# Edge-conditioned graph convolution, then graph attention with feed-forward and row normalisation

A Trainium2 kernel in raw Bass, and a series of changes to it. Each change is traced through the code, then its result is given.

The kernel runs one program per engine, and named semaphores order them. A boot part builds identity matrices, block weights, edge bases and segment masks. After it, the work goes through loops of `NB` blocks with up to `NJ` node or edge units each: a convolution phase, phases named C, B and D and, after a segment softmax, a final attention phase. The pool engine gathers and scatters rows by indirect DMA, the tensor engine transposes and multiplies into the PSUM banks `T`, `C` and `V`, the scalar engine evacuates banks and applies functions, and the vector engine does reductions, scans and normalisation. Each bank family has a ready and a done semaphore; the class `Uses` turns the running use number into a wait value, with `CREDIT` added to the done counts so that the first uses can start. Segment sums and maxima that cross partitions are joined by transposing tails, scanning them as a row and transposing the carries back.

## The inputs

The reference program's inputs, by name, type and shape:

~~~text
x: float32 [100000, 32]
src: int32 [50000]
dst: int32 [50000]
edge_attr_2: float32 [50000, 2]
L0_gnn_weight: float32 [9, 32, 32]
L0_gnn_root_w: float32 [32, 32]
L0_gnn_root_b: float32 [32]
L1_gnn_W_gat: float32 [32, 256]
L1_gnn_att_src: float32 [8, 32]
L1_gnn_att_dst: float32 [8, 32]
L1_gnn_bias_gat: float32 [32]
L1_gnn_w1: float32 [32, 128]
L1_gnn_b1: float32 [128]
L1_gnn_w2: float32 [128, 32]
L1_gnn_b2: float32 [32]
L1_gnn_g1: float32 [32]
L1_gnn_be1: float32 [32]
L1_gnn_g2: float32 [32]
L1_gnn_be2: float32 [32]
~~~

## The kernel

This version passes the check below. Parts that the changes do not touch are left out, as marked.

~~~python
import concourse.bass as bass
from concourse import mybir
from concourse.alu_op_type import AluOpType as ALU
from contextlib import ExitStack
F32 = mybir.dt.float32
I32 = mybir.dt.int32
ACT = mybir.ActivationFunctionType
AX = mybir.AxisListType
N, E, F, H, HID, KS = 100000, 50000, 32, 8, 128, 9
P = 125
TN = N // P
NB, NJ, CE = 5, 5, 16
SE = NJ * CE
TE = NB * SE
NC = NB * NJ
W = CE * F
G = CE // 4
GF = 4 * F
WT = G * P
EPS = 1e-5
SLOPE = 0.2
DMAS = 16 * CE
N_BOOT = 6 * 4 + 2 + 2 + 2 + 3
UNITS = {"C": 4, "B": 3, "D": 3}
FIRST = {"C": 0, "B": 20, "D": 35}
OUT_DONE = [NB * 32 + 16 * NB * sum(j < n for n in UNITS.values()) for j in range(NJ)]
CREDIT = 4
class Uses:
    def __init__(self, depth=1):
        self.depth, self.base, self.n = depth, 0, 0
    def next(self):
        self.at = self.base + self.n
        self.room = self.at + CREDIT - min(self.n, self.depth - 1)
        bank = self.n % self.depth
        self.n += 1
        return self.at, bank
    def loop(self, b, per):
        self.first = self.base + self.n
        self.base, self.n = self.first + b * per, 0
    def end(self, times, per):
        assert self.n == per, (self.n, per)
        self.base, self.n = self.first + times * per, 0
    def restart(self):
        self.base, self.n = self.base + self.n, 0
DIFF_T = (0, 3, 0, 3, 0)
NORMED = (2, 0)
HE = (0, 3, 4, 0, 3)
def waves(name, before):
    out = []
    for w in range(NJ if name else 2):
        wave = {}
        for part, lag in (("n3", 2), ("n2", 1), ("n1", 0), ("e2", 1), ("e1", 0)):
            back = w < lag
            phase, j = (before, w - lag + NJ) if back else (name, w - lag)
            if phase and (phase != "C" if part[0] == "e" else j < UNITS[phase]):
                wave[part] = (phase, j, back)
        out.append(wave)
    return out
PER = {name: dict(t=3 * n + (name != "C") * NJ * (3 if name == "B" else 2), c=3 * n + (name != "C") * NJ * 2, f=4 * n,
                  n=3 * n + (name != "C") * NJ, steps=4 * n + {"C": 2 * NJ, "B": 3 * NJ, "D": 3 * NJ + 1}[name])
       for name, n in UNITS.items()}
LOADED = [NB * 16 * (1 + sum(j < n for n in UNITS.values())) for j in range(NJ)]
def gnn_program(nc, x, src, dst, edge_attr, w0, root_w, root_b, w_gat, att_src, att_dst, bias_gat,
                w1, b1, w2, b2, g1, be1, g2, be2, out):
    x1_table = nc.dram_tensor("x1_table", [N + E, F], F32, kind="Internal").ap()
    x1_plain = nc.dram_tensor("x1_plain", [P, TN * F], F32, kind="Internal").ap()
    x1_dst = nc.dram_tensor("x1_dst", [NC, P, W], F32, kind="Internal").ap()
    base_dst = nc.dram_tensor("base_dst", [NC, P, W], F32, kind="Internal").ap()
# ... lines 69 to 73 left out
    with ExitStack() as ctx:
        sb = lambda name, shape, dt=F32: ctx.enter_context(nc.sbuf_tensor(name, shape, dt))
        ps = lambda name: ctx.enter_context(nc.psum_tensor(name, [128, 512], F32))
        sem = lambda name: ctx.enter_context(nc.semaphore(name))
# ... lines 78 to 81 left out
        self_logit = region1[:, H * TE:2 * H * TE]
        denom = region1[:, 2 * H * TE:3 * H * TE]
        masked = region1[:, 3 * H * TE:4 * H * TE]
        weighted = region1[:, 3 * H * TE:3 * H * TE + 2048]
        basis = region2[:, 0:TE * KS]
        products = region2[:, TE * KS:TE * KS + 2 * KS * GF]
        w0_bd = region2[:, TE * KS + 2 * KS * GF:TE * KS + 3 * KS * GF]
        attr = region1[:, 0:800]
        hats = region1[:, 800:3200]
        row_f = region1[0:33, 3200:3200 + 2 * NB * P]
        row_s = region1[0:1, 4500:4500 + 2 * NB * P]
        whole = region1[0:33, 5800:5800 + NB * P]
        row_i = region1[0:1, 6500:6500 + 2 * NB * P].bitcast(I32)
# ... lines 95 to 134 left out
        T = [ps(f"T{i}") for i in range(2)]
        C = [ps(f"C{i}") for i in range(2)]
        V = [ps(f"V{i}") for i in range(4)]
        VE = [V[0], V[1], C[1], T[1]]
        edges_in = sem("edges_in"); ends_in = sem("ends_in")
        boot_dma = sem("boot_dma"); boot_pool = sem("boot_pool"); boot_dve = sem("boot_dve")
        boot_pe = sem("boot_pe")
        ring_dma = [sem(f"ring_dma{j}") for j in range(NJ)]
        index_in = [sem(f"index_in{j}") for j in range(NJ)]
        ring_used = sem("ring_used")
        ring_saved = [sem(f"ring_saved{j}") for j in range(NJ)]
        ring_filled = sem("ring_filled")
        nodes_in = [sem(f"nodes_in{j}") for j in range(NJ)]
# ... lines 148 to 151 left out
        nodes_out = [sem(f"nodes_out{j}") for j in range(NJ)]
        spare_zero = sem("spare_zero")
        t_ready = sem("t_ready"); t_done = sem("t_done")
        c_ready = sem("c_ready"); c_done = sem("c_done")
        v_ready = sem("v_ready"); v_done = sem("v_done")
        f_ready = sem("f_ready"); f_done = sem("f_done")
        sq_ready = sem("sq_ready"); std_ready = sem("std_ready")
        var_ready = sem("var_ready")
        dve_step = sem("dve_step")
        tails_ready = sem("tails_ready")
        carry_ready = sem("carry_ready")
        exp_ready = sem("exp_ready")
        cleared = sem("cleared")
        exp_in = sem("exp_in")
        softmax_done = sem("softmax_done")
        sum_ready = sem("sum_ready")
        row_ready = sem("row_ready")
        stage_ready = sem("stage_ready")
        msgs_done = sem("msgs_done")
        block = ctx.enter_context(nc.Block())
        unit = lambda t, k: t[0:P, k, :]
        @block.sync
        def _(sp):
            n = [0]
            def load(to, frm, done=None, **kw):
                sp.dma_start(to, frm, **kw).then_inc(done or boot_dma, 16)
                n[0] += done is None
            def index_load(of, b, j, done):
                if done is not None:
                    sp.wait_ge(ring_dma[j], done)
                rows = of.rearrange("(b p j s) -> b p j s", b=NB, p=P, j=NJ)
                sp.dma_start(index[0:P, j, :], rows[b, :, j, :] if isinstance(b, int) else rows[bass.ds(b, 1), :, j, :]).then_inc(index_in[j], 16)
            for j in range(NJ):
                index_load(src, 0, j, None)
            load(dst_i[0:P, :].rearrange("p (b s) -> p b s", b=NB), edge_slots(dst), edges_in)
            load(attr[0:P, :].rearrange("p (b s) -> p b s", b=NB), edge_attr.rearrange("(b p s) a -> p b (s a)", b=NB, p=P), edges_in)
            for j in range(NJ):
                sp.dma_start(nodes[0:P, j, :], x_rows[:, j * 2 * W:(j + 1) * 2 * W]).then_inc(nodes_in[j], 16)
            sp.wait_ge(boot_dve, 1)
            ends = dst.rearrange("(c s) -> s c", s=SE)
            load(row_i[0:1, 0:NB * P], ends[0:1, :], ends_in, allow_slow_non_contiguous=True)
# ... lines 193 to 216 left out
            def a_chunk(b, j, more):
# ... lines 218 to 222 left out
                for to in (x1_rows, x1_plain):
                    sp.dma_start(to[:, bass.ds(c * 2 * W, 2 * W)], nodes[0:P, j, :]).then_inc(nodes_out[j], 16)
                if more:
                    sp.wait_ge(nodes_out[j], (b + 1) * 32)
                    sp.dma_start(nodes[0:P, j, :], x_rows[:, bass.ds((c + NJ) * 2 * W, 2 * W)]).then_inc(nodes_in[j], 16)
            sp.wait_ge(boot_dve, 2)
            with sp.Fori(0, NB - 1) as b:
                for j in range(NJ):
# ... lines 231 to 235 left out
            def node_load(u, i):
                sp.dma_start(nodes[0:P, i, 0:W], x1_plain[:, bass.ds(u * W, W)]).then_inc(nodes_in[i], 16)
            def node_store(u, i, ready):
                sp.wait_ge(nodes_ready, ready)
                sp.dma_start(out_rows[:, bass.ds(u * W, W)], nodes[0:P, i, 0:W]).then_inc(nodes_out[i], 16)
# ... lines 241 to 306 left out
        def _(pool):
            pool.memset(ident[:, :], 0.0).then_inc(boot_pe, 1)
            pool.memset(w0_bd[:, :], 0.0).then_inc(boot_pool, 1)
            pool.memset(root_bd[:, :], 0.0).then_inc(boot_pool, 1)
            pool.memset(w1_q[:, :, :], 0.0).then_inc(boot_pool, 1)
            pool.wait_ge(boot_pe, 1)
            pool.affine_select(out=ident[:, :], in_=ident[:, :], compare_op=ALU.not_equal, fill=1.0, base=0,
                               pattern=[[-1, 128]], channel_multiplier=1).then_inc(boot_pool, 1)
            pool.wait_ge(boot_pool, 4)
            pool.affine_select(out=ident_bias[:, :], in_=ident[:, :], compare_op=ALU.is_gt, fill=1.0, base=P,
                               pattern=[[0, 128]], channel_multiplier=-1).then_inc(boot_pool, 1)
            pool.iota(scatter_to[:, :], pattern=[[P * SE, NB], [1, SE]], base=N, channel_multiplier=SE).then_inc(boot_pool, 1)
            def gather(table, j):
                pool.sem_inc(cleared, 1)
                for s in range(CE):
                    pool.indirect_dma_start(
                        out=ring[0:P, j, s * F:(s + 1) * F], out_offset=None, in_=table[:, :],
                        in_offset=bass.IndirectOffsetOnAxis(ap=index[0:P, j, s:s + 1], axis=0)).then_inc(ring_dma[j], 16)
            with pool.Fori(0, NB) as b:
                for j in range(NJ):
                    pool.wait_ge(index_in[j], 16 * (b + 1))
                    pool.wait_ge(ring_used, b * NJ + j + 1)
                    gather(x, j)
            for j in range(NJ):
                pool.wait_ge(nodes_out[j], NB * 32)
            pool.wait_ge(spare_zero, NC * 16)
            with pool.Fori(0, NB) as b:
                for j in range(NJ):
                    pool.wait_ge(ring_filled, b * NJ + j + 1)
# ... lines 336 to 342 left out
            def b_block(b):
                for j in range(NJ):
                    pool.wait_ge(index_in[j], 16 * NB + 16 * (b + 1))
                    pool.wait_ge(ring_used, NC + b * NJ + j + 1)
                    if not isinstance(b, int):
                        pool.wait_ge(ring_saved[j], 32 * b)
                    gather(x1_table, j)
            b_block(0)
            with pool.Fori(1, NB) as b:
                b_block(b)
            with pool.Fori(0, NB) as b:
                for j in range(NJ):
                    pool.wait_ge(index_in[j], 16 * NB * 2 + 16 * (b + 1))
                    pool.wait_ge(ring_used, 2 * NC + b * NJ + j + 1)
                    pool.wait_ge(ring_saved[j], 32 * NB)
                    gather(x1_table, j)
            for j in range(NJ):
                pool.wait_ge(nodes_out[j], OUT_DONE[j])
            last_row = pool.to_reg(N - 1)
            with pool.Fori(0, NB) as b:
                for j in range(NJ):
                    pool.wait_ge(ring_filled, NC + b * NJ + j + 1)
                    pool.sem_inc(cleared, 1)
                    for s in range(CE):
                        pool.indirect_dma_start(
                            out=out[:, :], out_offset=bass.IndirectOffsetOnAxis(ap=index_out[0:P, j, s:s + 1], axis=0),
                            in_=ring[0:P, j, s * F:(s + 1) * F], in_offset=None,
                            bounds_check=last_row, oob_is_err=False).then_inc(ring_dma[j], 16)
        @block.tensor
        def _(pe):
            tq, cq, vq, fq = Uses(2), Uses(2), Uses(4), Uses(4)
            mm = nc.tensor.matmul
            pe.sem_inc(ring_used, NJ)
            def transpose(rows):
                at, bank = tq.next()
                pe.wait_ge(t_done, tq.room)
                for g in range(G):
                    i = nc.tensor.transpose(T[bank][:, g * P:(g + 1) * P], rows[:, g * GF:(g + 1) * GF], ident[0:P, 0:P])
                    i.then_inc(t_ready, 1) if g == G - 1 else None
                return at
            def product(cols_T, right, n=GF, bias=None, t_at=None, frees=None):
                at, bank = cq.next()
                pe.wait_ge(c_done, cq.room)
# ... lines 386 to 394 left out
                i.then_inc(c_ready, 1)
                return at
            pe.wait_ge(boot_pool, 6)
            pe.wait_ge(boot_dve, 2)
            for m in range(2):
                for q, (lo, hi) in enumerate(((0, 4 * P), (4 * P, NB * P))):
                    to = V[1][0:33, m * 128:m * 128 + P] if q else V[2 * m][0:33, 0:4 * P]
                    mm(to, ones[0:1, 0:33], row_s[0:1, m * NB * P + lo:m * NB * P + hi],
                       start=True, stop=True).then_inc(boot_pe, 1)
            pe.wait_ge(boot_dma, 16 * N_BOOT)
            nc.tensor.transpose(V[3][:, 256:256 + GF], root_bd[:, :], ident[:, :]).then_inc(boot_pe, 1)
            pe.wait_ge(t_done, CREDIT)
            def hidden(nT, quarters=range(4)):
                for t in quarters:
                    at, bank = fq.next()
                    pe.wait_ge(f_done, fq.room)
                    mm(V[4 - fq.depth + bank][:, 0:WT], w1_q[:, t, :], nT, start=True, stop=True).then_inc(f_ready, 1)
            def back(nT):
                at, bank = cq.next()
# ... lines 414 to 434 left out
            def values(j, g, pieces):
                for q in pieces:
                    at, bank = vq.next()
                    pe.wait_ge(v_done, vq.room)
                    mm(V[bank][0:P, 0:3 * GF], hT[:, HE[j], g * P:(g + 1) * P], w0_bd[:, q * 3 * GF:(q + 1) * 3 * GF],
                       start=True, stop=True).then_inc(v_ready, 1)
# ... lines 441 to 480 left out
                centred(2, t)
                weigh(3, 1, 2)
                if jh is not None:
                    st_t["h0"] = h[0]
            def a_block(b, first, last=False):
                for w in range(2 if last else NJ):
                    if first and w == 1:
                        pe.wait_ge(boot_dve, 4)
                    a_wave(None if last else w, None if first and w == 0 or last and w == 1 else (w - 1) % NJ,
                           None if first and w < 2 else (w - 2) % NJ, b)
            tq.restart(); cq.restart()
            a_block(0, True)
            tq.restart(); cq.restart(); vq.restart()
            lag_t, lags = tq.base - st_t["h0"], {k: cq.base - at for k, at in st.items()}
# ... lines 495 to 503 left out
            for half in (0, 1):
                pe.wait_ge((tails_ready, carry_ready)[half], 1)
                for bb in range(NB):
                    at, bank = tq.next()
                    pe.wait_ge(t_done, tq.room)
                    if half == 0:
                        nc.tensor.transpose(T[bank][0:F + 1, 0:P], tails[0:P, bb * (F + 1):(bb + 1) * (F + 1)], ident[0:P, 0:P]).then_inc(t_ready, 1)
                    else:
                        nc.tensor.transpose(T[bank][0:P, 0:F + 1], a_carry[:, bb * P:(bb + 1) * P], ident[0:F + 1, 0:F + 1]).then_inc(t_ready, 1)
            def wave_products(wave, loaded, gathered):
                t = {}
# ... lines 515 to 543 left out
                if "e1" in wave:
                    st["e1"] = product(xT[:, 0, :], center[:, :], t_at=t["e1"], frees=ring_used)
            pe.wait_ge(v_done, 12 * NC + CREDIT)
            loads = [NB * 16] * NJ
            def wave_block(name, before, b):
# ... lines 549 to 571 left out
            for m in (1, 2):
                pe.wait_ge(tails_ready, m + 1)
                for k in range(0, 2 * NB, 4):
                    at, bank = tq.next()
# ... lines 576 to 580 left out
                pe.wait_ge(t_done, tq.room)
                pe.wait_ge(carry_ready, m + 1)
                for i in range(2 * NB):
                    tr = nc.tensor.transpose(T[bank][0:P, i * H:(i + 1) * H], s_carry[i // NB][:, (i % NB) * P:(i % NB + 1) * P], ident[0:H, 0:H])
# ... lines 585 to 589 left out
            def x_rows(j, c):
                pe.wait_ge(stage_ready, c + 1)
                st["x"] = transpose(stage[0:P, :])
            def x_values(j, g):
                if g == 0:
                    pe.wait_ge(t_done, st["x"] + 1 + CREDIT)
                for q in range(2):
                    at, bank = vq.next()
                    pe.wait_ge(v_done, vq.room)
                    mm(VE[bank][0:P, :], hT[:, DIFF_T[j], g * P:(g + 1) * P], gat_bd[:, q * 512:(q + 1) * 512],
                       start=True, stop=True).then_inc(v_ready, 1)
            def e_block(x_block, y_block):
                x, y = x_block is not None, y_block is not None
                if x:
                    x_rows(0, x_block * NJ)
                for j in range(NJ):
                    y2 = y and j > 0
                    if y2:
                        pe.wait_ge(row_ready, y_block * NJ + j)
                        t = transpose(unit(hrow, NORMED[(j - 1) % 2]))
                    if x: x_values(j, 0)
                    if y2:
                        pe.wait_ge(t_done, t + 1 + CREDIT)
                        hidden(xT[:, 2, :], (0, 1))
                    if x: x_values(j, 1)
                    if y2: hidden(xT[:, 2, :], (2, 3))
                    if x: x_values(j, 2)
                    if x and j + 1 < NJ: x_rows(j + 1, x_block * NJ + j + 1)
                    if x: x_values(j, 3)
                    if y2: back(xT[:, 2, :])
                if y:
                    pe.wait_ge(row_ready, y_block * NJ + NJ)
                    t = transpose(unit(hrow, NORMED[(NJ - 1) % 2]))
                    pe.wait_ge(t_done, t + 1 + CREDIT)
                    hidden(xT[:, 2, :])
                if x:
                    at, bank = tq.next()
                    pe.wait_ge(t_done, tq.room)
                    pe.wait_ge(tails_ready, 1 + 2 + x_block + 1)
                    nc.tensor.transpose(T[bank][:, 0:P], tails[0:P, 0:128], ident[0:P, 0:P]).then_inc(t_ready, 1)
                if y:
                    back(xT[:, 2, :])
                if x:
                    at, bank = tq.next()
                    pe.wait_ge(t_done, tq.room)
                    pe.wait_ge(carry_ready, 1 + 2 + x_block + 1)
                    nc.tensor.transpose(T[bank][0:P, 0:128], carry_row[:, :], ident[:, :]).then_inc(t_ready, 1)
            e_block(0, None)
            tq.restart(); cq.restart(); vq.restart(); fq.restart()
# ... lines 639 to 642 left out
            e_block(None, NB - 1)
        @block.scalar
        def _(act):
            tq, cq, fq, nq = Uses(2), Uses(2), Uses(4), Uses()
            act.sem_inc(t_done, CREDIT)
            act.sem_inc(f_done, CREDIT)
            act.wait_ge(boot_dve, 2)
            def evac(to, rows=128, width=WT, func=ACT.Copy, **kw):
                at, bank = tq.next()
                act.wait_ge(t_ready, at + 1)
                nc.scalar.activation(to, T[bank][0:rows, 0:width], func, **kw).then_inc(t_done, 1)
            def square(k, rows=None):
                if rows is None:
                    at, bank = cq.next()
                    act.wait_ge(c_ready, at + 1)
                    rows = C[bank][0:P, :]
                nc.scalar.activation(unit(sq, k), rows, ACT.Square).then_inc(sq_ready, 1)
            def root(k):
                at, _ = nq.next()
                act.wait_ge(var_ready, at + 1)
                nc.scalar.activation(unit(std, k), unit(var, k), ACT.Sqrt, scale=1.0 / F, bias=cols[0:P, 3:4]).then_inc(std_ready, 1)
            def hidden(quarters=range(4)):
                for t in quarters:
                    at, bank = fq.next()
                    act.wait_ge(f_ready, at + 1)
                    nc.scalar.activation(hid[:, t, :], V[4 - fq.depth + bank][:, 0:WT], ACT.Relu, bias=cols[:, 0:1]).then_inc(f_done, 1)
            def affine():
                evac(xT[:, 2, :], func=ACT.Identity, scale=cols[:, 1:2], bias=cols[:, 2:3])
            def a_wave(jx, jh):
                x, h = jx is not None, jh is not None
                if h: evac(hT[:, HE[jh], :]); evac(hT[:, 1, :]); root(2)
                if x: evac(xT[:, 0, :]); square(0)
                if h: evac(nodes[0:P, jh, 0:W], rows=P, width=W); evac(hT[:, 2, :])
                if x: root(0); evac(xT[:, 1, :]); square(1)
                if h:
                    evac(nodes[0:P, jh, W:2 * W], rows=P, width=W)
                    act.wait_ge(t_done, tq.at + 1 + CREDIT)
                    act.sem_inc(nodes_ready, 1)
                if x: root(1); evac(xT[:, 2, :]); square(2)
            def a_block(first, last=False):
                for w in range(2 if last else NJ):
                    a_wave(None if last else w, None if first and w == 0 or last and w == 1 else (w - 1) % NJ)
# ... lines 685 to 697 left out
            def wave_block(name, before):
                for wave in waves(name, before):
# ... lines 700 to 711 left out
                    if "e2" in wave:
                        if wave["e2"][0] == "B":
                            evac(nodes[0:P, wave["e2"][1], W:2 * W], rows=P, width=W)
                            act.wait_ge(t_done, tq.at + 1 + CREDIT)
                            act.sem_inc(base_ready, 1)
                        cq.next()
# ... lines 718 to 728 left out
                    tq.end(NB - 1, per["t"]); cq.end(NB - 1, per["c"]); fq.end(NB - 1, per["f"]); nq.end(NB - 1, per["n"])
                before = name
            wave_block(None, "D")
            tq.restart()
            for m in range(2):
                if m == 1:
                    for k in range(2):
                        half = beta[0:P, k * H * TE // 2:(k + 1) * H * TE // 2]
                        act.wait_ge(exp_in, k + 1)
                        nc.scalar.activation(half, half, ACT.Exp).then_inc(exp_ready, 1)
                    nc.scalar.activation(self_logit[0:P, :], self_logit[0:P, :], ACT.Exp, scale=-1.0).then_inc(exp_ready, 1)
                for k in range(0, 2 * NB, 4):
                    n = min(4, 2 * NB - k) * P
                    evac(s_ends[:, 1 + k * P:1 + k * P + n], rows=H, width=n)
                evac(carry[0:P, 0:2 * NB * H], rows=P, width=2 * NB * H)
            tq.restart(); cq.restart(); tq.depth, cq.depth, fq.depth = 1, 1, 2; fq.restart()
            def x_stage(c):
                nc.scalar.activation(stage[0:P, :], diff[0:P, bass.ds(c * W, W)], ACT.Copy).then_inc(stage_ready, 1)
            def e_block(x_block, y_block):
                x, y = x_block is not None, y_block is not None
                if x:
                    x_stage(x_block * NJ)
                    evac(hT[:, DIFF_T[0], :])
                for j in range(NJ):
                    y2, more = y and j > 0, x and j + 1 < NJ
                    if y2: affine()
                    if more: x_stage(x_block * NJ + j + 1)
                    if y:
                        act.wait_ge(sum_ready, y_block * NJ + j + 1)
                        square(2, unit(hrow, 1))
                    if y2: hidden((0, 1))
                    if y2 and j > 1: root(3)
                    if y: root(2)
                    if y2: hidden((2, 3))
                    if more: evac(hT[:, DIFF_T[j + 1], :])
                    if y2: square(3)
                if y: affine(); hidden(); root(3)
                if x: evac(tails_row[0:F, 1:1 + P], rows=F, width=P)
                if y: square(3)
                if x: evac(carry[0:P, 0:F], rows=P, width=F)
                if y: root(3)
# ... lines 770 to 777 left out
        def _(dve):
            v = nc.vector
            steps = Uses()
            R = NB * P
# ... lines 782 to 784 left out
            def step(i):
                at, _ = steps.next()
                i.then_inc(dve_step, 1)
                dve.wait_ge(dve_step, at + 1)
# ... lines 789 to 792 left out
            v.memset(bias_row[:, :, :], 0.0)
            v.memset(next_i[:, :], -1).then_inc(boot_dve, 1)
            for a, value in ((ones, 1.0), (gat_bd, 0.0), (center, 0.0), (att_bd, 0.0), (src_bd, 0.0),
                             (stage, 0.0), (cont, 0.0), (cont_next, 0.0), (row_cont, 0.0), (row_pass, 0.0),
# ... lines 797 to 805 left out
            dve.wait_ge(ends_in, 64)
            v.tensor_copy(row_s, row_i[0:1, :]).then_inc(boot_dve, 1)
            dve.wait_ge(edges_in, 32)
            u = attr[0:P, :]
# ... lines 810 to 838 left out
            step(v.tensor_tensor(spare, spare, on, ALU.mult))
            step(v.tensor_tensor(spare, spare, dst_f[0:P, :], ALU.add))
            v.tensor_copy(scatter_to[0:P, :], spare)
            dve.wait_ge(boot_pe, 5)
            for m in range(2):
                v.tensor_copy(row_f[:, m * NB * P:m * NB * P + 4 * P], V[2 * m][0:33, 0:4 * P])
                i = v.tensor_copy(row_f[:, m * NB * P + 4 * P:(m + 1) * NB * P], V[1][0:33, m * 128:m * 128 + P])
            step(i)
            v.tensor_tensor(row_cont[:, 1:R], row_f[:, 1:R], row_f[:, R:2 * R - 1], ALU.is_equal)
            step(v.tensor_tensor(whole, row_f[:, 0:R], row_f[:, R:2 * R], ALU.is_equal))
            v.tensor_tensor(row_pass[:, 1:R], row_cont[:, 1:R], whole[:, 0:R - 1], ALU.mult)
            v.tensor_tensor(row_pass_back[:, 0:R - 1], row_cont[:, 1:R], whole[:, 1:R], ALU.mult)
            dve.wait_ge(boot_dma, 16 * N_BOOT)
            dve.wait_ge(boot_pe, 6)
            step(v.tensor_copy(root_bd[:, :], V[3][:, 256:256 + GF]))
            dve.sem_inc(boot_dve, 2)
            def spread(k):
                at, _ = nq.next()
                dve.wait_ge(sq_ready, at + 1)
                v.tensor_reduce(unit(var, k), slots(unit(sq, k)), AX.X, ALU.add).then_inc(var_ready, 1)
                return at
            def scale_of(k, at):
                dve.wait_ge(std_ready, at + 1)
                step(v.reciprocal(unit(rstd, k), unit(std, k)))
            def bank_ready():
# ... lines 864 to 876 left out
            def scan_block(rows, b):
                here = bass.ds(b * SE, SE)
                feature = rows[0:P, :].rearrange("p (t f) -> p t f", f=F)
                dve.wait_ge(msgs_done, rq.at + 1 + CREDIT)
                for f in range(F):
                    i = v.tensor_tensor_scan(feature[:, here, f], cont[0:P, here], feature[:, here, f], 0.0, ALU.mult, ALU.add)
# ... lines 883 to 917 left out
            def a_wave(x, cv):
                pending = []
                def products_of(g):
                    rq.next()
                    dve.wait_ge(msgs_done, rq.room)
                    for q in range(3):
                        at, bank = vq.next()
                        dve.wait_ge(v_ready, at + 1)
                        to = (g % 2) * KS * GF + q * 3 * GF
                        v.tensor_tensor(products[0:P, to:to + 3 * GF].rearrange("p (k o) -> p k o", o=F),
                                        V[bank][0:P, 0:3 * GF].rearrange("p (k o) -> p k o", o=F),
                                        basis[0:P, bass.ds((cv * G + g) * 4 * KS + q * 12, 12)].unsqueeze(2).to_broadcast([P, 12, F]),
                                        ALU.mult).then_inc(v_done, 1)
                    pending.append((g, at))
                def sum_of():
                    g, at = pending.pop(0)
                    dve.wait_ge(v_done, at + 1 + CREDIT)
                    v.tensor_reduce(msgs[0:P, bass.ds(cv * W + g * GF, GF)],
                                    products[0:P, (g % 2) * KS * GF:(g % 2 + 1) * KS * GF].rearrange("p (k c) -> p c k", k=KS),
                                    AX.X, ALU.add).then_inc(msgs_done, 1)
                back = cv is not None
                if back: products_of(0)
                if x: at = spread(0)
                if back: products_of(1); sum_of()
                if x: relu_rows(0, at); at = spread(1)
                if back: products_of(2); sum_of()
                if x: relu_rows(1, at)
                if back: products_of(3)
                if x: at = spread(2)
                if back: sum_of()
                if x: relu_rows(2, at)
                if back: sum_of()
            def a_block(b, first, last=False):
                for w in range(2 if last else NJ):
                    a_wave(not last, None if first and w < 2 else b * NJ + w - 2)
                    if first and w == 0:
                        make_weights()
                    if w == 1 and not first:
                        scan_block(msgs, b - 1)
# ... lines 957 to 985 left out
            step(v.reciprocal(degree[0:P, :], degree[0:P, :]))
            def finish_rows(x1_part, to, at, signal, with_be2=False):
                at_c = rows_over_std(3, at)
                if not with_be2:
                    v.tensor_tensor(slots(x1_part), slots(x1_part), be2_b[0:P, :].unsqueeze(1).to_broadcast([P, CE, F]), ALU.add)
                dve.wait_ge(c_done, at_c + 1 + CREDIT)
                step(v.tensor_tensor(slots(unit(hrow, 3)), slots(unit(hrow, 3)), g2_b[0:P, :].unsqueeze(1).to_broadcast([P, CE, F]), ALU.mult))
                v.tensor_tensor(to, x1_part, unit(hrow, 3), ALU.add).then_inc(signal, 1)
            heads_of = lambda a: a[0:P, :].rearrange("p (h t) -> p h t", h=H)
            def logits_dst(c):
# ... lines 996 to 1000 left out
                own = heads_of(self_logit)[:, :, now]
                v.tensor_tensor(own, logits[:, 0:H, :], heads_of(beta)[:, :, now], ALU.add).then_inc(c_done, 1)
                dve.wait_ge(c_done, cq.at + 1 + CREDIT)
                step(v.scalar_tensor_tensor(out=own, in0=own, scalar=SLOPE, in1=own, op0=ALU.mult, op1=ALU.max))
# ... lines 1005 to 1046 left out
                        kept = ring[0:P, wave["e1"][1], :]
                        v.tensor_tensor(slots(kept), slots(kept), be2_b[0:P, :].unsqueeze(1).to_broadcast([P, CE, F]), ALU.add).then_inc(rows_kept, 1)
            before = None
            for name in "CBD":
                per = PER[name]
                tq.restart(); cq.restart()
                for w, wave in enumerate(waves(name, before)):
                    wave_rows(name, 0, w, wave)
                lag = cq.base + cq.n - st.get("h", 0)
                with dve.Fori(0, NB - 1) as b:
                    cq.loop(b, per["c"]); nq.loop(b, per["n"]); steps.loop(b, per["steps"])
                    st["h"] = cq.base - lag
                    for w, wave in enumerate(waves(name, name)):
# ... lines 1060 to 1067 left out
            def to_segments(a):
                for h in range(H):
                    own = heads_of(a)[:, h, ::-1]
                    i = v.tensor_tensor_scan(own, cont_next[0:P, ::-1], own, 0.0, ALU.mult, ALU.max)
                step(i)
            def join(a, op):
                ends = tails[0:P, 0:2 * NB * H].rearrange("p (d b h) -> p d h b", d=2, h=H)
                by = lambda x: x[0:P, :].rearrange("p (h b s) -> p h b s", h=H, b=NB)
                v.tensor_copy(ends[:, 0], by(a)[:, :, :, SE - 1])
                v.tensor_copy(ends[:, 1], by(a)[:, :, :, 0]).then_inc(tails_ready, 1)
                for _ in range(0, 2 * NB, 4):
                    at, _ = tq.next()
                dve.wait_ge(t_done, at + 1 + CREDIT)
                v.tensor_tensor(s_in[0], s_ends[:, 0:R], row_cont[0:H, :], ALU.mult)
                v.memset(s_in[1][:, R - 1:R], 0.0)
                step(v.tensor_tensor(s_in[1][:, 0:R - 1], s_ends[:, R + 2:2 * R + 1], row_cont[0:H, 1:R], ALU.mult))
                v.tensor_tensor_scan(s_carry[0], row_pass[0:H, :], s_in[0], 0.0, ALU.mult, op)
                v.tensor_tensor_scan(s_carry[1][:, ::-1], row_pass_back[0:H, ::-1], s_in[1][:, ::-1], 0.0, ALU.mult, op).then_inc(carry_ready, 1)
                at, _ = tq.next()
                dve.wait_ge(t_done, at + 1 + CREDIT)
                for d, mask in enumerate((head, tail)):
                    step(v.tensor_tensor(by(masked), mask[0:P, :].rearrange("p (b s) -> p b s", b=NB).unsqueeze(1).to_broadcast([P, H, NB, SE]),
                                         carry[0:P, 0:2 * NB * H].rearrange("p (d b h) -> p d h b", d=2, h=H)[:, d].unsqueeze(3).to_broadcast([P, H, NB, SE]),
                                         ALU.mult))
                    step(v.tensor_tensor(a[0:P, :], a[0:P, :], masked[0:P, :], op))
            for j in range(4):
                dve.wait_ge(nodes_out[j], OUT_DONE[j])
                dve.wait_ge(ring_saved[j], NB * 32)
            v.memset(s_ends[:, 0:1], 0.0)
            to_segments(self_logit)
            join(self_logit, ALU.max)
            for k in range(2):
                half = slice(k * H * TE // 2, (k + 1) * H * TE // 2)
                v.tensor_tensor(beta[0:P, half], beta[0:P, half], self_logit[0:P, half], ALU.subtract).then_inc(exp_in, 1)
            for h in range(H):
                dve.wait_ge(exp_ready, 1 + h // (H // 2))
                i = v.tensor_tensor_scan(heads_of(denom)[:, h, :], cont[0:P, :], heads_of(beta)[:, h, :], 0.0, ALU.mult, ALU.add)
            step(i)
            to_segments(denom)
            join(denom, ALU.add)
            dve.wait_ge(exp_ready, 3)
            step(v.scalar_tensor_tensor(out=denom[0:P, :], in0=self_logit[0:P, :], scalar=1e-16, in1=denom[0:P, :], op0=ALU.add, op1=ALU.add))
            step(v.reciprocal(denom[0:P, :], denom[0:P, :]))
            step(v.tensor_tensor(beta[0:P, :], beta[0:P, :], denom[0:P, :], ALU.mult))
            for a in (tails_row, carry_last):
                i = v.memset(a[:, :], 0.0)
            step(i)
            dve.sem_inc(softmax_done, 1)
            tq.restart(); cq.restart(); vq.restart(); tq.depth, cq.depth = 1, 1; rq.restart()
            def x_products(c, g, pending):
                rq.next()
                dve.wait_ge(msgs_done, rq.room)
                for q in range(2):
                    at, bank = vq.next()
# ... lines 1122 to 1128 left out
            def x_sum(c, pending):
                g, at = pending.pop(0)
                dve.wait_ge(v_done, at + 1 + CREDIT)
                v.tensor_reduce(diff[0:P, bass.ds(c * W + g * GF, GF)],
                                weighted[0:P, (g % 2) * H * GF:(g % 2 + 1) * H * GF].rearrange("p (h c) -> p c h", h=H),
                                AX.X, ALU.add).then_inc(msgs_done, 1)
            def e_block(x_block, y_block):
                x, y = x_block is not None, y_block is not None
                pending, spreads = [], {}
                def y_sum(j):
                    c = y_block * NJ + j
                    if j > 0:
                        dve.wait_ge(row_ready, y_block * NJ + j)
                    step(v.tensor_tensor(slots(unit(hrow, 1)), carry[0:P, 0:F].unsqueeze(1).to_broadcast([P, CE, F]),
                                         wide(head[0:P, bass.ds(c * CE, CE)]), ALU.mult))
                    step(v.tensor_tensor(unit(hrow, 1), unit(hrow, 1), diff[0:P, bass.ds(c * W, W)], ALU.add))
                    dve.wait_ge(nodes_in[j], LOADED[j] + (y_block + 1) * 32)
                    v.tensor_tensor(unit(hrow, 1), unit(hrow, 1), nodes[0:P, j, W:2 * W], ALU.add).then_inc(sum_ready, 1)
                def y_norm(j):
                    scale_of(2, spreads["sum"])
                    v.tensor_tensor(slots(unit(hrow, NORMED[j % 2])), slots(unit(hrow, 1)), wide(unit(rstd, 2)), ALU.mult).then_inc(row_ready, 1)
                def y_finish(j):
                    dve.wait_ge(ring_dma[j], (4 * NB + y_block) * DMAS)
                    c = y_block * NJ + j
                    v.tensor_copy(index_out[0:P, j, :], scatter_to[0:P, bass.ds(c * CE, CE)])
                    finish_rows(nodes[0:P, j, 0:W], ring[0:P, j, :], spreads["ff"], ring_filled, True)
                    dve.wait_ge(ring_filled, NC + c + 1)
                    dve.sem_inc(rows_used, 1)
                for j in range(NJ):
                    cx = x_block * NJ + j if x else None
                    if y: y_sum(j)
                    if x: x_products(cx, 0, pending)
                    if y and j > 1: spreads["ff"] = spread(3)
                    if y: spreads["sum"] = spread(2)
                    if x: x_products(cx, 1, pending); x_sum(cx, pending)
                    if y: y_norm(j)
                    if x: x_products(cx, 2, pending); x_sum(cx, pending)
                    if y and j > 1: y_finish(j - 2)
                    if x: x_products(cx, 3, pending); x_sum(cx, pending); x_sum(cx, pending)
                if y:
                    spreads["ff"] = spread(3)
                if x:
                    feature = scan_block(diff, x_block)
                    v.tensor_copy(tails[0:P, 0:F].rearrange("p (a f) -> p a f", a=1),
                                  feature[:, bass.ds(x_block * SE + SE - 1, 1), :]).then_inc(tails_ready, 1)
                if y:
                    y_finish(NJ - 2)
                if x:
                    for _ in range(NJ + (NJ if y else 0) + 1):
                        at, _ = tq.next()
                    dve.wait_ge(t_done, at + 1 + CREDIT)
                    step(v.tensor_tensor(carry_in[0:F, :], tails_row[0:F, 0:P], row_cont[0:F, bass.ds(x_block * P, P)], ALU.mult))
                    v.tensor_tensor_scan(carry_row[0:F, :], row_pass[0:F, bass.ds(x_block * P, P)], carry_in[0:F, :], carry_last[0:F, 0:1],
                                         ALU.mult, ALU.add).then_inc(carry_ready, 1)
                    at, _ = tq.next()
                if y:
                    spreads["ff"] = spread(3)
                    y_finish(NJ - 1)
                if x:
                    dve.wait_ge(t_done, at + 1 + CREDIT)
                    v.tensor_copy(tails_row[0:F, 0:1], tails_row[0:F, P:P + 1])
                    step(v.tensor_copy(carry_last[0:F, :], carry_row[0:F, P - 1:P]))
            e_block(0, None)
            tq.restart(); cq.restart(); vq.restart(); rq.restart()
            with dve.Fori(0, NB - 1) as b:
                tq.loop(b, 2 * NJ + 2); cq.loop(b, NJ); vq.loop(b, 8 * NJ); nq.loop(b, 2 * NJ); rq.loop(b, 4 * NJ)
                steps.loop(b, 3 + 5 * NJ)
                e_block(b + 1, b)
                tq.end(NB - 1, 2 * NJ + 2); cq.end(NB - 1, NJ); vq.end(NB - 1, 8 * NJ); nq.end(NB - 1, 2 * NJ); rq.end(NB - 1, 4 * NJ)
                steps.end(NB - 1, 3 + 5 * NJ)
            e_block(None, NB - 1)
_INS = ["x", "src", "dst", "edge_attr_2", "L0_gnn_weight", "L0_gnn_root_w", "L0_gnn_root_b", "L1_gnn_W_gat",
        "L1_gnn_att_src", "L1_gnn_att_dst", "L1_gnn_bias_gat", "L1_gnn_w1", "L1_gnn_b1", "L1_gnn_w2", "L1_gnn_b2",
        "L1_gnn_g1", "L1_gnn_be1", "L1_gnn_g2", "L1_gnn_be2"]
def kernel(**inputs):
    import numpy as np
# ... lines 1205 to 1208 left out
    for name in _INS:
        a = np.ascontiguousarray(inputs[name])
        arrays[f"in_{name}"] = a
        args.append(nc.dram_tensor(f"in_{name}", a.shape, mybir.dt.from_np(a.dtype), kind="ExternalInput").ap())
    out = nc.dram_tensor("out_rows", (N, F), F32, kind="ExternalOutput").ap()
# ... lines 1214 to 1217 left out
~~~

## The check

Each version is built for the chip and then run in the instruction-level simulator with its race detector on. The run must end, and the outputs must be finite and agree with the reference within bounds. A version can fail by a data race (a PSUM bank conflict among them), a semaphore race, a deadlock, NaN or inf, wrong values, a read of memory that it has not written, or a refusal by the build. The simulator fills memory that was never written with NaN and refuses most reads of bytes that still belong to an earlier tile.

## Change 1, to the kernel above

~~~diff
--- before.py
+++ after.py
@@ -484,8 +484,6 @@
                     st_t["h0"] = h[0]
             def a_block(b, first, last=False):
                 for w in range(2 if last else NJ):
-                    if first and w == 1:
-                        pe.wait_ge(boot_dve, 4)
                     a_wave(None if last else w, None if first and w == 0 or last and w == 1 else (w - 1) % NJ,
                            None if first and w < 2 else (w - 2) % NJ, b)
             tq.restart(); cq.restart()
@@ -646,7 +644,7 @@
             tq, cq, fq, nq = Uses(2), Uses(2), Uses(4), Uses()
             act.sem_inc(t_done, CREDIT)
             act.sem_inc(f_done, CREDIT)
-            act.wait_ge(boot_dve, 2)
+            act.wait_ge(boot_dve, 4)
             def evac(to, rows=128, width=WT, func=ACT.Copy, **kw):
                 at, bank = tq.next()
                 act.wait_ge(t_ready, at + 1)
~~~

The change removes the tensor engine's wait for `boot_dve` to reach 4 in `a_block` and raises the scalar engine's opening wait on `boot_dve` from 2 to 4. Two things are to be checked: whether `boot_dve` reaches 4 without any scalar engine work after that wait, and whether every tensor engine use of `root_bd` and `V[3]` after boot is ordered behind the vector engine's copy through `t_done`.

The printed increments of `boot_dve` are 1 from the `next_i` memset, 1 from the `row_s` copy and 2 from `dve.sem_inc(boot_dve, 2)`. Before the last of these, the vector engine waits on loads and on `boot_pe` up to 6, which one pool memset, four row products and the `root_bd` transpose supply. The tensor engine's `pe.wait_ge(t_done, CREDIT)` is fed by `act.sem_inc(t_done, CREDIT)`, placed before the scalar wait. So, in the printed lines, 4 needs no scalar work behind that wait.

In wave 0 `jh` is None and the scalar engine makes three `evac` calls, into `xT` 0, 1 and 2. The third use of `T` has `at` 2 and `room` 2 + 4 - 1 = 5. A `t_done` of 5 takes one real evacuation, which follows `boot_dve` 4, and `step` completes the `root_bd` copy before that.

The removed wait stood before wave 1, where node rows first leave through `T`. The third argument of `a_wave`, the unit whose `V` products are made, is None until wave 2. Both come after the third `T` use in the tensor program, so the copy precedes them.

Verdict: it passes the check.

Result: the version passed the check.

## Change 2, to the kernel above

This one passes the check and is taken as given; some later changes start from it.

~~~diff
--- before.py
+++ after.py
@@ -138,7 +138,7 @@
         VE = [V[0], V[1], C[1], T[1]]
         edges_in = sem("edges_in"); ends_in = sem("ends_in")
         boot_dma = sem("boot_dma"); boot_pool = sem("boot_pool"); boot_dve = sem("boot_dve")
-        boot_pe = sem("boot_pe")
+        boot_pe = sem("boot_pe"); boot_act = sem("boot_act")
         ring_dma = [sem(f"ring_dma{j}") for j in range(NJ)]
         index_in = [sem(f"index_in{j}") for j in range(NJ)]
         ring_used = sem("ring_used")
@@ -155,11 +155,9 @@
         c_ready = sem("c_ready"); c_done = sem("c_done")
         v_ready = sem("v_ready"); v_done = sem("v_done")
         f_ready = sem("f_ready"); f_done = sem("f_done")
-        sq_ready = sem("sq_ready"); std_ready = sem("std_ready")
-        var_ready = sem("var_ready")
+        sq_ready = sem("sq_ready"); var_ready = sem("var_ready"); std_ready = sem("std_ready")
         dve_step = sem("dve_step")
-        tails_ready = sem("tails_ready")
-        carry_ready = sem("carry_ready")
+        tails_ready = sem("tails_ready"); carry_ready = sem("carry_ready")
         exp_ready = sem("exp_ready")
         cleared = sem("cleared")
         exp_in = sem("exp_in")
~~~

## Change 3, on top of change 2

~~~diff
--- before.py
+++ after.py
@@ -13,6 +13,7 @@
 SE = NJ * CE
 TE = NB * SE
 NC = NB * NJ
+CN = TN // NC
 W = CE * F
 G = CE // 4
 GF = 4 * F
@@ -85,7 +86,7 @@
         weighted = region1[:, 3 * H * TE:3 * H * TE + 2048]
         basis = region2[:, 0:TE * KS]
         products = region2[:, TE * KS:TE * KS + 2 * KS * GF]
-        w0_bd = region2[:, TE * KS + 2 * KS * GF:TE * KS + 3 * KS * GF]
+        w0_bd = region2[:, 5904:5904 + KS * GF]
         attr = region1[:, 0:800]
         hats = region1[:, 800:3200]
         row_f = region1[0:33, 3200:3200 + 2 * NB * P]
@@ -164,10 +165,10 @@
         softmax_done = sem("softmax_done")
         sum_ready = sem("sum_ready")
         row_ready = sem("row_ready")
-        stage_ready = sem("stage_ready")
-        msgs_done = sem("msgs_done")
+        stage_ready = sem("stage_ready"); msgs_done = sem("msgs_done")
         block = ctx.enter_context(nc.Block())
         unit = lambda t, k: t[0:P, k, :]
+        BOOT = 0
         @block.sync
         def _(sp):
             n = [0]
@@ -314,17 +315,19 @@
             pool.affine_select(out=ident_bias[:, :], in_=ident[:, :], compare_op=ALU.is_gt, fill=1.0, base=P,
                                pattern=[[0, 128]], channel_multiplier=-1).then_inc(boot_pool, 1)
             pool.iota(scatter_to[:, :], pattern=[[P * SE, NB], [1, SE]], base=N, channel_multiplier=SE).then_inc(boot_pool, 1)
-            def gather(table, j):
+            def gather(table, rows, j):
                 pool.sem_inc(cleared, 1)
                 for s in range(CE):
                     pool.indirect_dma_start(
                         out=ring[0:P, j, s * F:(s + 1) * F], out_offset=None, in_=table[:, :],
                         in_offset=bass.IndirectOffsetOnAxis(ap=index[0:P, j, s:s + 1], axis=0)).then_inc(ring_dma[j], 16)
-            with pool.Fori(0, NB) as b:
-                for j in range(NJ):
-                    pool.wait_ge(index_in[j], 16 * (b + 1))
-                    pool.wait_ge(ring_used, b * NJ + j + 1)
-                    gather(x, j)
+            def gather_phase(table, rows, phase, used, saved=False):
+                with pool.Fori(0, NB) as b:
+                    for j in range(NJ):
+                        pool.wait_ge(index_in[j], 16 * NB * phase + 16 * (b + 1))
+                        pool.wait_ge(ring_used, NC * used + b * NJ + j + 1)
+                        gather(table, rows, j)
+            gather_phase(x, N, 0, 0)
             for j in range(NJ):
                 pool.wait_ge(nodes_out[j], NB * 32)
             pool.wait_ge(spare_zero, NC * 16)
@@ -344,7 +347,7 @@
                     pool.wait_ge(ring_used, NC + b * NJ + j + 1)
                     if not isinstance(b, int):
                         pool.wait_ge(ring_saved[j], 32 * b)
-                    gather(x1_table, j)
+                    gather(x1_table, N + E, j)
             b_block(0)
             with pool.Fori(1, NB) as b:
                 b_block(b)
@@ -353,7 +356,7 @@
                     pool.wait_ge(index_in[j], 16 * NB * 2 + 16 * (b + 1))
                     pool.wait_ge(ring_used, 2 * NC + b * NJ + j + 1)
                     pool.wait_ge(ring_saved[j], 32 * NB)
-                    gather(x1_table, j)
+                    gather(x1_table, N + E, j)
             for j in range(NJ):
                 pool.wait_ge(nodes_out[j], OUT_DONE[j])
             last_row = pool.to_reg(N - 1)
@@ -371,7 +374,7 @@
             tq, cq, vq, fq = Uses(2), Uses(2), Uses(4), Uses(4)
             mm = nc.tensor.matmul
             pe.sem_inc(ring_used, NJ)
-            def transpose(rows):
+            def transpose(rows, then=None):
                 at, bank = tq.next()
                 pe.wait_ge(t_done, tq.room)
                 for g in range(G):
@@ -396,8 +399,7 @@
             pe.wait_ge(boot_dve, 2)
             for m in range(2):
                 for q, (lo, hi) in enumerate(((0, 4 * P), (4 * P, NB * P))):
-                    to = V[1][0:33, m * 128:m * 128 + P] if q else V[2 * m][0:33, 0:4 * P]
-                    mm(to, ones[0:1, 0:33], row_s[0:1, m * NB * P + lo:m * NB * P + hi],
+                    mm(V[2 * m + q][0:33, 0:hi - lo], ones[0:1, 0:33], row_s[0:1, m * NB * P + lo:m * NB * P + hi],
                        start=True, stop=True).then_inc(boot_pe, 1)
             pe.wait_ge(boot_dma, 16 * N_BOOT)
             nc.tensor.transpose(V[3][:, 256:256 + GF], root_bd[:, :], ident[:, :]).then_inc(boot_pe, 1)
@@ -840,7 +842,7 @@
             dve.wait_ge(boot_pe, 5)
             for m in range(2):
                 v.tensor_copy(row_f[:, m * NB * P:m * NB * P + 4 * P], V[2 * m][0:33, 0:4 * P])
-                i = v.tensor_copy(row_f[:, m * NB * P + 4 * P:(m + 1) * NB * P], V[1][0:33, m * 128:m * 128 + P])
+                i = v.tensor_copy(row_f[:, m * NB * P + 4 * P:(m + 1) * NB * P], V[2 * m + 1][0:33, 0:P])
             step(i)
             v.tensor_tensor(row_cont[:, 1:R], row_f[:, 1:R], row_f[:, R:2 * R - 1], ALU.is_equal)
             step(v.tensor_tensor(whole, row_f[:, 0:R], row_f[:, R:2 * R], ALU.is_equal))
@@ -849,7 +851,7 @@
             dve.wait_ge(boot_dma, 16 * N_BOOT)
             dve.wait_ge(boot_pe, 6)
             step(v.tensor_copy(root_bd[:, :], V[3][:, 256:256 + GF]))
-            dve.sem_inc(boot_dve, 2)
+            v.memset(var[:, :, :], 0.0).then_inc(boot_dve, 2)
             def spread(k):
                 at, _ = nq.next()
                 dve.wait_ge(sq_ready, at + 1)
@@ -1048,6 +1050,7 @@
             for name in "CBD":
                 per = PER[name]
                 tq.restart(); cq.restart()
+                start = tq.base
                 for w, wave in enumerate(waves(name, before)):
                     wave_rows(name, 0, w, wave)
                 lag = cq.base + cq.n - st.get("h", 0)
@@ -1189,11 +1192,11 @@
             e_block(0, None)
             tq.restart(); cq.restart(); vq.restart(); rq.restart()
             with dve.Fori(0, NB - 1) as b:
-                tq.loop(b, 2 * NJ + 2); cq.loop(b, NJ); vq.loop(b, 8 * NJ); nq.loop(b, 2 * NJ); rq.loop(b, 4 * NJ)
-                steps.loop(b, 3 + 5 * NJ)
+                STEPS = 3 + 5 * NJ
+                tq.loop(b, 2 * NJ + 2); cq.loop(b, NJ); vq.loop(b, 8 * NJ); nq.loop(b, 2 * NJ); rq.loop(b, 4 * NJ); steps.loop(b, STEPS)
                 e_block(b + 1, b)
                 tq.end(NB - 1, 2 * NJ + 2); cq.end(NB - 1, NJ); vq.end(NB - 1, 8 * NJ); nq.end(NB - 1, 2 * NJ); rq.end(NB - 1, 4 * NJ)
-                steps.end(NB - 1, 3 + 5 * NJ)
+                steps.end(NB - 1, STEPS)
             e_block(None, NB - 1)
 _INS = ["x", "src", "dst", "edge_attr_2", "L0_gnn_weight", "L0_gnn_root_w", "L0_gnn_root_b", "L1_gnn_W_gat",
         "L1_gnn_att_src", "L1_gnn_att_dst", "L1_gnn_bias_gat", "L1_gnn_w1", "L1_gnn_b1", "L1_gnn_w2", "L1_gnn_b2",
~~~

The change moves the boot row products to `V[2 * m + q]`, replaces a `boot_dve` increment with a `var` memset that carries it, writes the `w0_bd` offset as a number and reshapes `gather`. Two things are to be checked: whether the `var` memset precedes every other use of `var`, and whether the `root_bd` transpose into `V[3]` is ordered against the vector engine's read of that bank.

`v.memset(var[:, :, :], 0.0).then_inc(boot_dve, 2)` follows the `root_bd` copy with no `step` around it. `spread` writes `unit(var, k)` after waiting on `sq_ready` alone. The scalar engine that raises `sq_ready` opens at `boot_dve` 2, and the tensor engine waits for 4 only at `w == 1`. In wave 0 no printed wait puts the memset's completion ahead of `spread(0)`. Whether or not two writes by one engine are a fault, they lie later in the vector program than the next point.

With m = 1 and q = 1 the product now goes to `V[3][0:33, 0:125]`. One pool increment and four products make `boot_pe` 5, and on 5 the vector engine goes on to read `V[2 * m + 1][0:33, 0:P]`. The tensor engine meanwhile waits only for `boot_dma` before it transposes `root_bd` into `V[3][:, 256:256 + GF]`.

Its `boot_pe` 6 is awaited after that read, and it waits for no vector read of `V[3]`. `V[3]` holds 512 fp32 per partition, one bank. The Trainium skill's page "PSUM — Partial Sum Buffer" says two engines in one bank and quadrant collide even on disjoint columns, so the read races the transpose.

Verdict: it fails with a data race.

Result: the version failed with a data race.

~~~text
PsumBankConflict: PSUM bank conflict (core 0): DVE READ(V3) and the earlier PE WRITE(V3) both use PSUM bank 7, partitions 0-31, and nothing orders them: the earlier instruction is PE instruction #5 and engine DVE is only synchronized with PE instructions through #4. Two engines may not access one 2048-byte PSUM bank within the same 32-partition quadrant at the same time, reads included and whether or not their bytes overlap (here partitions 0-127 on PE and 0-32 on DVE): the bank is one single-ported RAM per partition and the hardware does not arbitrate. On trn2 the NEFF runs to completion and NRT reports TRAINIUM_NC_ERROR_TYPE_PSUM_COLLISION (NRT_EXEC_COMPLETED_WITH_ERR, code 1004), a colliding read can return corrupted data and a colliding Activation or DVE write is mostly dropped; measured for every pairing of a PE write, an Activation read or write and a DVE read or write in one block, clean across quadrants and across banks. Order the two with a semaphore wait, or put them on different banks. (neuron-cc's scheduler fences such pairs, in a pass concourse does not run; Tile serializes the accesses to each PSUM bank.)
[cut]
~~~

## Change 4, on top of change 2

This one passes the check and is taken as given; later changes start from it.

~~~diff
--- before.py
+++ after.py
@@ -13,6 +13,7 @@
 SE = NJ * CE
 TE = NB * SE
 NC = NB * NJ
+CN = TN // NC
 W = CE * F
 G = CE // 4
 GF = 4 * F
@@ -85,7 +86,7 @@
         weighted = region1[:, 3 * H * TE:3 * H * TE + 2048]
         basis = region2[:, 0:TE * KS]
         products = region2[:, TE * KS:TE * KS + 2 * KS * GF]
-        w0_bd = region2[:, TE * KS + 2 * KS * GF:TE * KS + 3 * KS * GF]
+        w0_bd = region2[:, 5904:5904 + KS * GF]
         attr = region1[:, 0:800]
         hats = region1[:, 800:3200]
         row_f = region1[0:33, 3200:3200 + 2 * NB * P]
@@ -164,10 +165,10 @@
         softmax_done = sem("softmax_done")
         sum_ready = sem("sum_ready")
         row_ready = sem("row_ready")
-        stage_ready = sem("stage_ready")
-        msgs_done = sem("msgs_done")
+        stage_ready = sem("stage_ready"); msgs_done = sem("msgs_done")
         block = ctx.enter_context(nc.Block())
         unit = lambda t, k: t[0:P, k, :]
+        BOOT = 0
         @block.sync
         def _(sp):
             n = [0]
@@ -314,17 +315,19 @@
             pool.affine_select(out=ident_bias[:, :], in_=ident[:, :], compare_op=ALU.is_gt, fill=1.0, base=P,
                                pattern=[[0, 128]], channel_multiplier=-1).then_inc(boot_pool, 1)
             pool.iota(scatter_to[:, :], pattern=[[P * SE, NB], [1, SE]], base=N, channel_multiplier=SE).then_inc(boot_pool, 1)
-            def gather(table, j):
+            def gather(table, rows, j):
                 pool.sem_inc(cleared, 1)
                 for s in range(CE):
                     pool.indirect_dma_start(
                         out=ring[0:P, j, s * F:(s + 1) * F], out_offset=None, in_=table[:, :],
                         in_offset=bass.IndirectOffsetOnAxis(ap=index[0:P, j, s:s + 1], axis=0)).then_inc(ring_dma[j], 16)
-            with pool.Fori(0, NB) as b:
-                for j in range(NJ):
-                    pool.wait_ge(index_in[j], 16 * (b + 1))
-                    pool.wait_ge(ring_used, b * NJ + j + 1)
-                    gather(x, j)
+            def gather_phase(table, rows, phase, used, saved=False):
+                with pool.Fori(0, NB) as b:
+                    for j in range(NJ):
+                        pool.wait_ge(index_in[j], 16 * NB * phase + 16 * (b + 1))
+                        pool.wait_ge(ring_used, NC * used + b * NJ + j + 1)
+                        gather(table, rows, j)
+            gather_phase(x, N, 0, 0)
             for j in range(NJ):
                 pool.wait_ge(nodes_out[j], NB * 32)
             pool.wait_ge(spare_zero, NC * 16)
@@ -344,7 +347,7 @@
                     pool.wait_ge(ring_used, NC + b * NJ + j + 1)
                     if not isinstance(b, int):
                         pool.wait_ge(ring_saved[j], 32 * b)
-                    gather(x1_table, j)
+                    gather(x1_table, N + E, j)
             b_block(0)
             with pool.Fori(1, NB) as b:
                 b_block(b)
@@ -353,7 +356,7 @@
                     pool.wait_ge(index_in[j], 16 * NB * 2 + 16 * (b + 1))
                     pool.wait_ge(ring_used, 2 * NC + b * NJ + j + 1)
                     pool.wait_ge(ring_saved[j], 32 * NB)
-                    gather(x1_table, j)
+                    gather(x1_table, N + E, j)
             for j in range(NJ):
                 pool.wait_ge(nodes_out[j], OUT_DONE[j])
             last_row = pool.to_reg(N - 1)
@@ -371,7 +374,7 @@
             tq, cq, vq, fq = Uses(2), Uses(2), Uses(4), Uses(4)
             mm = nc.tensor.matmul
             pe.sem_inc(ring_used, NJ)
-            def transpose(rows):
+            def transpose(rows, then=None):
                 at, bank = tq.next()
                 pe.wait_ge(t_done, tq.room)
                 for g in range(G):
@@ -1048,6 +1051,7 @@
             for name in "CBD":
                 per = PER[name]
                 tq.restart(); cq.restart()
+                start = tq.base
                 for w, wave in enumerate(waves(name, before)):
                     wave_rows(name, 0, w, wave)
                 lag = cq.base + cq.n - st.get("h", 0)
@@ -1189,11 +1193,11 @@
             e_block(0, None)
             tq.restart(); cq.restart(); vq.restart(); rq.restart()
             with dve.Fori(0, NB - 1) as b:
-                tq.loop(b, 2 * NJ + 2); cq.loop(b, NJ); vq.loop(b, 8 * NJ); nq.loop(b, 2 * NJ); rq.loop(b, 4 * NJ)
-                steps.loop(b, 3 + 5 * NJ)
+                STEPS = 3 + 5 * NJ
+                tq.loop(b, 2 * NJ + 2); cq.loop(b, NJ); vq.loop(b, 8 * NJ); nq.loop(b, 2 * NJ); rq.loop(b, 4 * NJ); steps.loop(b, STEPS)
                 e_block(b + 1, b)
                 tq.end(NB - 1, 2 * NJ + 2); cq.end(NB - 1, NJ); vq.end(NB - 1, 8 * NJ); nq.end(NB - 1, 2 * NJ); rq.end(NB - 1, 4 * NJ)
-                steps.end(NB - 1, 3 + 5 * NJ)
+                steps.end(NB - 1, STEPS)
             e_block(None, NB - 1)
 _INS = ["x", "src", "dst", "edge_attr_2", "L0_gnn_weight", "L0_gnn_root_w", "L0_gnn_root_b", "L1_gnn_W_gat",
         "L1_gnn_att_src", "L1_gnn_att_dst", "L1_gnn_bias_gat", "L1_gnn_w1", "L1_gnn_b1", "L1_gnn_w2", "L1_gnn_b2",
~~~

## Change 5, on top of change 4

~~~diff
--- before.py
+++ after.py
@@ -139,7 +139,7 @@
         VE = [V[0], V[1], C[1], T[1]]
         edges_in = sem("edges_in"); ends_in = sem("ends_in")
         boot_dma = sem("boot_dma"); boot_pool = sem("boot_pool"); boot_dve = sem("boot_dve")
-        boot_pe = sem("boot_pe"); boot_act = sem("boot_act")
+        boot_pe = sem("boot_pe")
         ring_dma = [sem(f"ring_dma{j}") for j in range(NJ)]
         index_in = [sem(f"index_in{j}") for j in range(NJ)]
         ring_used = sem("ring_used")
@@ -156,9 +156,11 @@
         c_ready = sem("c_ready"); c_done = sem("c_done")
         v_ready = sem("v_ready"); v_done = sem("v_done")
         f_ready = sem("f_ready"); f_done = sem("f_done")
-        sq_ready = sem("sq_ready"); var_ready = sem("var_ready"); std_ready = sem("std_ready")
+        sq_ready = sem("sq_ready"); std_ready = sem("std_ready")
+        var_ready = sem("var_ready")
         dve_step = sem("dve_step")
-        tails_ready = sem("tails_ready"); carry_ready = sem("carry_ready")
+        tails_ready = sem("tails_ready")
+        carry_ready = sem("carry_ready")
         exp_ready = sem("exp_ready")
         cleared = sem("cleared")
         exp_in = sem("exp_in")
@@ -399,11 +401,11 @@
             pe.wait_ge(boot_dve, 2)
             for m in range(2):
                 for q, (lo, hi) in enumerate(((0, 4 * P), (4 * P, NB * P))):
-                    to = V[1][0:33, m * 128:m * 128 + P] if q else V[2 * m][0:33, 0:4 * P]
-                    mm(to, ones[0:1, 0:33], row_s[0:1, m * NB * P + lo:m * NB * P + hi],
+                    mm(V[2 * m + q][0:33, 0:hi - lo], ones[0:1, 0:33], row_s[0:1, m * NB * P + lo:m * NB * P + hi],
                        start=True, stop=True).then_inc(boot_pe, 1)
             pe.wait_ge(boot_dma, 16 * N_BOOT)
-            nc.tensor.transpose(V[3][:, 256:256 + GF], root_bd[:, :], ident[:, :]).then_inc(boot_pe, 1)
+            nc.tensor.transpose(T[0][:, 0:GF], root_bd[:, :], ident[:, :]).then_inc(boot_pe, 1)
+            pe.wait_ge(boot_dve, 4)
             pe.wait_ge(t_done, CREDIT)
             def hidden(nT, quarters=range(4)):
                 for t in quarters:
@@ -485,8 +487,6 @@
                     st_t["h0"] = h[0]
             def a_block(b, first, last=False):
                 for w in range(2 if last else NJ):
-                    if first and w == 1:
-                        pe.wait_ge(boot_dve, 4)
                     a_wave(None if last else w, None if first and w == 0 or last and w == 1 else (w - 1) % NJ,
                            None if first and w < 2 else (w - 2) % NJ, b)
             tq.restart(); cq.restart()
@@ -647,7 +647,7 @@
             tq, cq, fq, nq = Uses(2), Uses(2), Uses(4), Uses()
             act.sem_inc(t_done, CREDIT)
             act.sem_inc(f_done, CREDIT)
-            act.wait_ge(boot_dve, 2)
+            act.wait_ge(boot_dve, 4)
             def evac(to, rows=128, width=WT, func=ACT.Copy, **kw):
                 at, bank = tq.next()
                 act.wait_ge(t_ready, at + 1)
@@ -733,10 +733,8 @@
             tq.restart()
             for m in range(2):
                 if m == 1:
-                    for k in range(2):
-                        half = beta[0:P, k * H * TE // 2:(k + 1) * H * TE // 2]
-                        act.wait_ge(exp_in, k + 1)
-                        nc.scalar.activation(half, half, ACT.Exp).then_inc(exp_ready, 1)
+                    act.wait_ge(exp_in, 1)
+                    nc.scalar.activation(beta[0:P, :], beta[0:P, :], ACT.Exp).then_inc(exp_ready, 1)
                     nc.scalar.activation(self_logit[0:P, :], self_logit[0:P, :], ACT.Exp, scale=-1.0).then_inc(exp_ready, 1)
                 for k in range(0, 2 * NB, 4):
                     n = min(4, 2 * NB - k) * P
@@ -843,7 +841,7 @@
             dve.wait_ge(boot_pe, 5)
             for m in range(2):
                 v.tensor_copy(row_f[:, m * NB * P:m * NB * P + 4 * P], V[2 * m][0:33, 0:4 * P])
-                i = v.tensor_copy(row_f[:, m * NB * P + 4 * P:(m + 1) * NB * P], V[1][0:33, m * 128:m * 128 + P])
+                i = v.tensor_copy(row_f[:, m * NB * P + 4 * P:(m + 1) * NB * P], V[2 * m + 1][0:33, 0:P])
             step(i)
             v.tensor_tensor(row_cont[:, 1:R], row_f[:, 1:R], row_f[:, R:2 * R - 1], ALU.is_equal)
             step(v.tensor_tensor(whole, row_f[:, 0:R], row_f[:, R:2 * R], ALU.is_equal))
@@ -851,8 +849,8 @@
             v.tensor_tensor(row_pass_back[:, 0:R - 1], row_cont[:, 1:R], whole[:, 1:R], ALU.mult)
             dve.wait_ge(boot_dma, 16 * N_BOOT)
             dve.wait_ge(boot_pe, 6)
-            step(v.tensor_copy(root_bd[:, :], V[3][:, 256:256 + GF]))
-            dve.sem_inc(boot_dve, 2)
+            step(v.tensor_copy(root_bd[:, :], T[0][:, 0:GF]))
+            v.memset(var[:, :, :], 0.0).then_inc(boot_dve, 2)
             def spread(k):
                 at, _ = nq.next()
                 dve.wait_ge(sq_ready, at + 1)
@@ -1098,16 +1096,14 @@
             v.memset(s_ends[:, 0:1], 0.0)
             to_segments(self_logit)
             join(self_logit, ALU.max)
-            for k in range(2):
-                half = slice(k * H * TE // 2, (k + 1) * H * TE // 2)
-                v.tensor_tensor(beta[0:P, half], beta[0:P, half], self_logit[0:P, half], ALU.subtract).then_inc(exp_in, 1)
+            step(v.tensor_tensor(beta[0:P, :], beta[0:P, :], self_logit[0:P, :], ALU.subtract))
+            dve.sem_inc(exp_in, 1)
+            dve.wait_ge(exp_ready, 2)
             for h in range(H):
-                dve.wait_ge(exp_ready, 1 + h // (H // 2))
                 i = v.tensor_tensor_scan(heads_of(denom)[:, h, :], cont[0:P, :], heads_of(beta)[:, h, :], 0.0, ALU.mult, ALU.add)
             step(i)
             to_segments(denom)
             join(denom, ALU.add)
-            dve.wait_ge(exp_ready, 3)
             step(v.scalar_tensor_tensor(out=denom[0:P, :], in0=self_logit[0:P, :], scalar=1e-16, in1=denom[0:P, :], op0=ALU.add, op1=ALU.add))
             step(v.reciprocal(denom[0:P, :], denom[0:P, :]))
             step(v.tensor_tensor(beta[0:P, :], beta[0:P, :], denom[0:P, :], ALU.mult))
~~~

The change reassigns the boot products and `root_bd` transpose to other PSUM banks, rearranges the `boot_dve` waits and signal, and merges the two `beta` exponentials into one. Two things are to be checked: whether boot accesses to `T[0]` and `V[3]` are ordered between the engines with `boot_dve` able to reach 4, and whether the new `exp_in` and `exp_ready` counts cover every access to `beta` and `self_logit`.

The four products fill `V[0]` to `V[3]` and bring `boot_pe` from 1 to 5, where the vector engine copies them out. The `root_bd` transpose goes to `T[0]` and makes 6; the vector engine waits for 6, copies `T[0]` inside `step`, and then the `var` memset adds 2 to `boot_dve`, giving 1 + 1 + 2 = 4. The tensor engine raises 6 before its own wait for 4, and no printed boot step before 4 needs scalar work, so no circle forms. Tensor and scalar engines both hold until 4, which puts later accesses to `T[0]` and `V[3]` behind the vector reads. `spread` waits on `sq_ready`, raised only past that point, so it follows the memset.

The full `beta` subtraction completes in `step` before `dve.sem_inc(exp_in, 1)`, so the scalar engine overwrites `beta` and `self_logit` after they were read. Its two exponentials each add 1 to `exp_ready`. `dve.wait_ge(exp_ready, 2)` therefore requires both, and it stands before the `denom` scans of `beta` and the later read of `self_logit`. The exponentials precede the scalar evacuations that `join(denom, ALU.add)` needs.

Verdict: it passes the check.

Result: the version passed the check.
